# A change to a kernel

A Trainium2 kernel in raw Bass. Each change is traced through the code before it is run; then its result is given, and at the end why.

## The inputs

The reference program's inputs, by name, type and shape:

~~~text
x: float32 [8, 64, 512]
ctx_1024: float32 [8, 1601, 512]
mask_SxS2_ik0: int32 [64, 1601]
L0_xattn_Wq: float32 [512, 512]
L0_xattn_Wk: float32 [512, 512]
L0_xattn_Wv: float32 [512, 512]
L0_xattn_gru_wih: float32 [1536, 512]
L0_xattn_gru_whh: float32 [1536, 512]
L0_xattn_gru_bih: float32 [1536]
L0_xattn_gru_bhh: float32 [1536]
L0_xattn_slot_norm_w: float32 [512]
L0_xattn_input_norm_w: float32 [512]
L0_attn_ln_w: float32 [512]
L0_attn_ln_b: float32 [512]
L0_attn_A_log: float32 [512, 16]
L0_attn_B_mat: float32 [512, 16]
L0_attn_C_mat: float32 [512, 16]
L0_attn_D_vec: float32 [512]
L0_attn_out_w: float32 [512, 512]
L0_attn_out_b: float32 [512]
L0_attn_ln2_w: float32 [512]
L0_attn_ln2_b: float32 [512]
L0_attn_ffn1_w: float32 [2048, 512]
L0_attn_ffn1_b: float32 [2048]
L0_attn_ffn2_w: float32 [512, 2048]
L0_attn_ffn2_b: float32 [512]
L0_ffn_conv_w: float32 [512, 512, 3]
L0_ffn_conv_b: float32 [512]
L0_ffn_wqkv: float32 [1536, 512]
L0_ffn_bqkv: float32 [1536]
L0_ffn_wo: float32 [512, 512]
L0_ffn_bo: float32 [512]
L0_ffn_ln1_g: float32 [512]
L0_ffn_ln1_b: float32 [512]
L0_ffn_gate_w: float32 [512, 8]
L0_ffn_gate_b: float32 [8]
L0_ffn_w1: float32 [8, 512, 2048]
L0_ffn_b1: float32 [8, 2048]
L0_ffn_w2: float32 [8, 2048, 512]
L0_ffn_b2: float32 [8, 512]
L0_ffn_ln2_g: float32 [512]
L0_ffn_ln2_b: float32 [512]
L1_xattn_Wq: float32 [512, 512]
L1_xattn_bq: float32 [512]
L1_xattn_Wk: float32 [512, 512]
L1_xattn_bk: float32 [512]
L1_xattn_Wv: float32 [512, 512]
L1_xattn_bv: float32 [512]
L1_xattn_Wo: float32 [512, 512]
L1_xattn_bo: float32 [512]
L1_attn_Wq: float32 [512, 512]
L1_attn_bq: float32 [512]
L1_attn_Wk: float32 [512, 512]
L1_attn_bk: float32 [512]
L1_attn_Wv: float32 [512, 512]
L1_attn_bv: float32 [512]
L1_attn_Wo: float32 [512, 512]
L1_attn_bo: float32 [512]
L1_ffn_router_w: float32 [512, 8]
L1_ffn_w1: float32 [8, 512, 2048]
L1_ffn_w2: float32 [8, 2048, 512]
~~~

## The kernel

This version passes the check below. Parts that the changes do not touch are left out, as marked.

~~~python
import numpy as np
import concourse.bass as bass
from concourse import mybir
from contextlib import ExitStack, contextmanager
FP32, BF16, I32 = mybir.dt.float32, mybir.dt.bfloat16, mybir.dt.int32
FP32R = mybir.dt.float32r
ALU, ACT, AX = mybir.AluOpType, mybir.ActivationFunctionType, mybir.AxisListType
B, S, D = 8, 64, 512
T = B * S
P = 128
KC = D // P
M = 1601
MT = -(-M // P)
MP = MT * P
MLAST = M - (MT - 1) * P
HALF = [(0, 6), (6, MT - 6)]
# ... lines 17 to 47 left out
SQ = ["ident", "ones_d", "ones", "causal0", "causal1", "earlier", "rot"]
class Marks:
    def __init__(self):
        self.at, self.per = {}, {}
class Steps:
# ... lines 53 to 55 left out
    def load(self, key, name=None, by=16):
        self.count[key] = self.count.get(key, 0) + by
# ... lines 58 to 60 left out
    def step(self, name=None, by=1):
        return self.load(self.own_key, name, by)
    def same(self, name, other=None):
        self.new.at[name] = self.new.at[other] if other else (self.own_key, self.count[self.own_key], self.inside)
    def done(self, name, back=0):
        key, n, loop = self.marks.at.get(name, (self.own_key, 1, None))
        per, reps = self.marks.per.get((loop, key), (0, 1))
        if loop is None:
            return self.sems[key], n
        if loop == self.inside:
            assert n - per * back >= 0, (name, n, per)
            return self.sems[key], n - per * back + self.i * per
        return self.sems[key], n + per * (reps - 1)
    def last(self, *names, back=0):
        last = {}
        for name in names:
            key, n, _ = self.marks.at.get(name, (self.own_key, 1, None))
            if n >= last.get(key, (0, None))[0]:
# ... lines 79 to 81 left out
        self.new.at[name] = (key, self.count[key], loop)
    def own(self):
        n = self.count.get(self.own_key, 0)
        if self.inside is not None:
            n = n + self.i * self.marks.per.get((self.inside, self.own_key), (0, 1))[0]
        return self.sems[self.own_key], n
    @contextmanager
    def loop(self, eng, name, reps):
        before = dict(self.count)
# ... lines 91 to 94 left out
        for key, n in list(self.count.items()):
            per = n - before.get(key, 0)
# ... lines 97 to 104 left out
def build(nc, marks, new, t, stages=(1, 2, 3, 4, 5, 6)):
    ctx = ExitStack()
    with ctx:
# ... lines 108 to 113 left out
        X = sb("X", [P, KC, T])
        TS = [sb(f"T{k}", [P, KC, T]) for k in range(6)]
        ring = [sb(f"ring{s}", [P, KC, D]) for s in range(RING)]
        RA, RB, RC = (sb(n, [P, MT * D]) for n in ("RA", "RB", "RC"))
        n0 = HALF[0][1]
        CT = [RA[:, 0:KC * n0 * P].rearrange("p (c m) -> p c m", c=KC),
              RA[:, KC * n0 * P:KC * MP].rearrange("p (c m) -> p c m", c=KC)]
        CN = [RB[:, 0:n0 * D].rearrange("p (m d) -> p m d", d=D),
              RB[:, n0 * D:MT * D].rearrange("p (m d) -> p m d", d=D)]
# ... lines 123 to 127 left out
        C = {n: sq[:, k, :] for k, n in enumerate(SQ)}
# ... lines 129 to 131 left out
        kconv = sb("kconv", [P, KC, S])
        RN = sb("RN", [P, B, MT])
# ... lines 134 to 136 left out
        misc = sb("misc", [P, 512])
# ... lines 138 to 140 left out
        PTs = sb("PTs", [P, MT, P])
# ... lines 142 to 148 left out
        CL = [part("C_low0", "RA", 0, n0 * P), part("C_low1", "RA", n0 * P / D, HALF[1][1] * P)]
        CH = [part("C_high0", "T4", 0, n0 * P), part("C_high1", "T0", 0, HALF[1][1] * P)]
# ... lines 151 to 160 left out
        PS = ctx.enter_context(nc.psum_tensor("PS", [P, 8, 512], FP32))
# ... lines 162 to 189 left out
        slot, before, place = {}, {}, 0
        last = [None] * RING
        for name, tile in order:
# ... lines 193 to 199 left out
            else:
                slot[name] = OWN_SLOT.get(name, place % RING)
# ... lines 202 to 204 left out
        before_wk_high = before.get("s4.wo")
# ... lines 206 to 227 left out
        bank_reader = {}
        def linear_pe(pe, at, tag, terms, banks, outs, after=(), chunks=None):
            for due in at.last(*after):
                pe.wait_ge(*due)
            for n, oc in enumerate(outs):
                k = banks[n % len(banks)]
                if bank_reader.get(k):
# ... lines 235 to 255 left out
        def norm_var(pe, at, tag, squared):
            if bank_reader.get(6):
                pe.wait_ge(*at.done(bank_reader[6]))
            for c in range(KC):
                pe.wait_ge(*at.done(f"{tag}.square.{c}"))
                mm = pe.matmul(bank(6), C["ones_d"], squared[:, c, :], start=(c == 0), stop=(c == KC - 1))
            mm.then_inc(*at.step(f"{tag}.var"))
            bank_reader[6] = f"{tag}.root"
        def token_sums(pe, at, done, x, ready, cols):
            for c in range(KC):
                if c < len(ready):
                    pe.wait_ge(*at.done(ready[c]))
                for u in range(NTG):
                    mm = pe.matmul(PS[u * HD:(u + 1) * HD, 6, cols], C["ones_d"][:, 0:HD], x[:, c, u * P:(u + 1) * P],
                                   start=(c == 0), stop=(c == KC - 1))
            mm.then_inc(*at.step(done))
        def spread(k0):
            return PS[:, k0:k0 + NTG, 3 * P:4 * P]
        def by_group(a):
            return a.rearrange("p (u t) -> p u t", u=NTG)
        def spread_pe(pe, at, done, ready, x, k0):
            pe.wait_ge(*at.done(ready))
            for u in range(NTG):
                r = slice(u * HD, (u + 1) * HD)
                mm = pe.matmul(PS[:, k0 + u, 3 * P:4 * P], C["ident"][r, u * HD:u * HD + 1].broadcast_to([HD, P]), x[r, :], start=True, stop=True)
            mm.then_inc(*at.step(done))
        def norm_mean(pe, at, tag, x, after, k0=0):
            if bank_reader.get(6):
                pe.wait_ge(*at.done(bank_reader[6]))
            token_sums(pe, at, f"{tag}.mean", x, after, slice(0, P))
            for k in range(k0, k0 + NTG):
                if k != 6 and bank_reader.get(k):
# ... lines 288 to 292 left out
        def norm_scale(pe, at, tag, k0=0):
# ... lines 294 to 302 left out
        def norm_act(act, at, tag, eps, xc):
            act.activation(unread[:, :], C["ident"][:, 0:1], ACT.Sqrt).then_inc(*at.step())
# ... lines 305 to 308 left out
        def norm_centre(dve, at, tag, x, xc, k0=0):
# ... lines 310 to 312 left out
            for c in range(KC):
                dve.tensor_tensor(by_group(xc[:, c, :]), by_group(x[:, c, :]), spread(k0), ALU.subtract).then_inc(*at.step(f"{tag}.centred.{c}"))
        def norm_inverse(dve, at, tag):
            dve.wait_ge(*at.done(f"{tag}.root"))
            dve.reciprocal(RSTD, RSTD).then_inc(*at.step(f"{tag}.inverse"))
        def norm_apply(dve, at, tag, xc, y, w=None, b=None, k0=0):
            dve.wait_ge(*at.done(f"{tag}.scale"))
            for c in range(KC):
                if w:
                    op = dve.scalar_tensor_tensor(out=by_group(y[:, c, :]), in0=by_group(xc[:, c, :]), scalar=v(w, c), in1=spread(k0),
                                                    op0=ALU.mult, op1=ALU.mult)
                else:
                    op = dve.tensor_tensor(by_group(y[:, c, :]), by_group(xc[:, c, :]), spread(k0), ALU.mult)
# ... lines 326 to 330 left out
        def norm_dve(dve, at, tag, x, y, w=None, b=None, xc=None, k0=0):
# ... lines 332 to 334 left out
        def triple(pe, ps, high, w, c, oc, xh, xl, start, stop):
            a, b = high[:, c, oc * P:(oc + 1) * P], ring_part[slot[w]][:, c, oc * P:(oc + 1) * P]
            pe.matmul(ps, a, xh, start=start, stop=False)
            pe.matmul(ps, a, xl, start=False, stop=False)
            return pe.matmul(ps, b, xh, start=False, stop=stop)
        SL, SN, UP, RG, ZG = TS[0], TS[1], TS[2], TS[3], TS[4]
# ... lines 341 to 347 stand in the diff
        PAIRS = B // 2
        PBANK = (0, 1, 7, 0)
        GATES = (0, 2, 1)
# ... lines 351 to 357 stand in the diff
               for r in (RA, RB)]
        CN0 = RC[:, 0:MT * D].rearrange("p (m d) -> p m d", d=D)
        CN1 = [TS[k // 4][:, k % 4, :] for k in range(12, 24)] + [PR[:, 1, 0:D]]
        def cn(u, m):
            return CN1[m] if u else CN0[:, m, :]
        def pair(a, b):
# ... lines 364 to 367 left out
        def s1_pool(pool, at):
            def transposed(L, b, u, h):
                m0, n = HALF[h][0] * P, SCOLS[h][1][1]
                pool.dma_start(CT1[u][h][:, :, 0:n], t["ctxT"][b * 2 + u, :, :, m0:m0 + n])\
                    .then_inc(*at.load(f"ctxT_loaded{u}{h}", f"{L}.ct{h}.{u}.{b}"))
            def natural(L, b, u, h):
                m0, mt = HALF[h]
                if u == 0:
                    pool.dma_start(CN0[:, m0:m0 + mt - h, :], t["ctxN"][b * 2, :, m0:m0 + mt - h, :])\
                        .then_inc(*at.load(f"ctxN_loaded{u}{h}", f"{L}.cn{h}.{u}.{b}"))
                    if h:
                        pool.dma_start(CN0[0:MLAST, MT - 1, :], t["ctxN"][b * 2, 0:MLAST, MT - 1, :])\
# ... lines 380 to 385 left out
                if h:
                    pool.dma_start(CN1[MT - 1][0:MLAST, :], t["ctxN"][b * 2 + 1, 0:MLAST, MT - 1, :])\
                        .then_inc(*at.load(f"ctxN_loaded{u}{h}", f"{L}.cn{h}.{u}.{b}"))
            for x in (CN0[:, MT - 1, :], CN1[MT - 1], ss[:, M:MP]):
# ... lines 390 to 399 left out
            for it in range(3):
                L, N = f"s1.{it}", f"s1.{it + 1}"
                for b in range(PAIRS - 1):
# ... lines 403 to 411 left out
                for h in (0, 1):
                    pool.wait_ge(*at.done(f"{L}.U{h}.{PAIRS - 2}"))
                    for u in (0, 1):
                        natural(L, PAIRS - 1, u, h)
                if it == 2:
                    continue
                pool.wait_ge(*at.done(f"{L}.cn1.1.{PAIRS - 1}"))
                if it == 0:
                    pool.wait_ge(*at.done(f"s1.m{GATES[-1]}.stored"))
                for h in (0, 1):
                    pool.wait_ge(*at.done(f"{L}.S{h}.{PAIRS - 1}"))
                    transposed(N, 0, 1, h)
                for h in (0, 1):
                    pool.wait_ge(*at.done(f"{L}.U{h}.{PAIRS - 1}"))
# ... lines 426 to 432 left out
        def s1_pe(pe, at):
            def merged(j, kcs):
                g = GATES[j]
                for kc in kcs:
                    k = MBANK[j][kc]
                    if bank_reader.get(k):
# ... lines 439 to 449 left out
            def product(oc):
# ... lines 451 to 454 left out
                if bank_reader.get(k):
# ... lines 456 to 460 left out
            norm_mean(pe, at, "s1.ln", X, [], 2)
# ... lines 462 to 469 left out
            for it in range(3):
# ... lines 471 to 487 left out
                def transposes(b, h):
                    m0, mt = HALF[h]
# ... lines 490 to 492 left out
                    for k in (4, 5):
                        if bank_reader.get(k):
                            pe.wait_ge(*at.done(bank_reader[k]))
                        bank_reader[k] = f"{L}.st{h}.{b}"
                    for j in range(mt):
                        mm = pe.transpose(PS[:, 4 + j // 4, j % 4 * P:(j % 4 + 1) * P], ss[:, (m0 + j) * P:(m0 + j + 1) * P], C["ident"])
                    mm.then_inc(*at.step(f"{L}.T{h}.{b}"))
                def updates(b, h):
                    m0, mt = HALF[h]
                    pe.wait_ge(*at.done(f"{L}.ar{h}.{b}"))
                    for u in (0, 1):
                        pe.wait_ge(*at.done(f"{L}.cn{h}.{u}.{b}"))
                    if h == 0 and bank_reader.get(6):
                        pe.wait_ge(*at.done(bank_reader[6]))
                    for m in range(m0, m0 + mt):
                        for u in (0, 1):
# ... lines 509 to 521 stand in the diff
                        pe.wait_ge(*at.done(bank_reader[7]))
                    for c in range(KC):
                        mm = pe.transpose(PS[:, 7, c * P:(c + 1) * P], UN[:, c * P:(c + 1) * P], C["ident"])
                    mm.then_inc(*at.step(f"{L}.UT.{b}"))
                    bank_reader[7] = f"{L}.ut.{b}"
                if it:
                    pe.wait_ge(*at.done(f"{L}.G"))
                for oc in range(KC):
                    if bank_reader.get(oc):
# ... lines 531 to 542 left out
                def recurrent(k, between=None):
# ... lines 544 to 546 left out
                    for oc in range(KC):
                        if k == 1 and oc == 2:
                            turn(PAIRS - 1)
                        if oc == 1 and between:
                            between()
                        if first and bank_reader.get(banks + oc):
# ... lines 553 to 565 left out
                def ahead_of(b, between=None):
                    if b == PAIRS:
# ... lines 568 to 572 left out
                for b in range(PAIRS):
# ... lines 574 to 578 left out
                    elif it == 0 and b + 1 < PAIRS:
# ... lines 580 to 583 left out
                    elif it == 0:
# ... lines 585 to 588 left out
                        merged(2, (3,))
                        ahead_of(PAIRS)
                    else:
                        transposes(b, 0)
                        if b:
                            turn(b - 1)
# ... lines 595 to 601 stand in the diff
            def product_out(oc):
                act.wait_ge(*at.done(f"s1.G.{oc}"))
                act.activation(wt("s1.0.G")[:, oc, :], bank(PBANK[oc]), ACT.Copy, scale=v("slot_w", oc)).then_inc(*at.step(f"s1.G.{oc}.out"))
            def merged_out(j, kcs):
                g = GATES[j]
                for kc in kcs:
                    act.wait_ge(*at.done(f"s1.m{g}.{kc}"))
                    if j == 0:
                        act.wait_ge(*at.done("s1.0.qb.1"))
                    if j == 1:
                        act.wait_ge(*at.done(f"s1.m{GATES[0]}.stored"))
                    act.activation(SPARE[j][kc], bank(MBANK[j][kc]).rearrange("p (c k) -> p c k", c=KC), ACT.Copy,
                                   scale=v("in_w", kc)).then_inc(*at.step(f"s1.m{g}.{kc}.out"))
                    act.wait_ge(*at.own())
                    act.dma_start(scratch[1 + g][:, kc, :].rearrange("p (c k) -> p c k", c=KC), SPARE[j][kc])\
                        .then_inc(*at.load(f"merged_stored{g}", f"s1.m{g}.stored"))
            def q_out(L, oc):
                act.wait_ge(*at.done(f"{L}.q.{oc}"))
                act.activation(SN[:, oc, :], bank(oc), ACT.Copy, scale=inws[:, oc:oc + 1]).then_inc(*at.step(f"{L}.q.{oc}.out"))
# ... lines 621 to 626 stand in the diff
            def root(b):
                act.wait_ge(*at.done(f"s1.0.msq.{b}"))
                act.activation(ssq, ssq, ACT.Sqrt).then_inc(*at.step(f"s1.0.root.{b}"))
            act.activation(unread[:, :], C["ident"][:, 0:1], ACT.Sqrt).then_inc(*at.step())
            for c in range(KC):
# ... lines 632 to 639 left out
            for it in range(3):
                L = f"s1.{it}"
                if it:
                    act.activation(unread[:, :], C["ident"][:, 0:1], ACT.Sqrt).then_inc(*at.step())
# ... lines 644 to 650 left out
                if it:
                    act.wait_ge(*at.done(f"s1.{it - 1}.qb.{PAIRS - 1}"))
# ... lines 653 to 655 left out
                def scores_out(b, h):
                    m0, mt = HALF[h]
# ... lines 658 to 667 left out
                def exps(b, h):
                    m0, mt = HALF[h]
                    x = A_[:, m0:m0 + mt, :]
# ... lines 671 to 686 left out
                    root(0)
                scores_out(0, 0)
                scores_out(0, 1)
                for b in range(PAIRS):
                    if it == 0 and b:
# ... lines 692 to 704 stand in the diff
                    exps(b, 1)
                    if it == 0 and b == 0:
                        merged_out(0, range(KC))
                    if b + 1 < PAIRS:
                        scores_out(b + 1, 0)
                        scores_out(b + 1, 1)
                    if it == 0 and b == 1:
                        merged_out(1, (1, 2, 3))
                    if it == 0 and b == 2:
                        merged_out(2, (0, 1))
                    if b == PAIRS - 2:
# ... lines 716 to 720 left out
                updates_out(PAIRS - 1)
# ... lines 722 to 754 left out
        def diagonals_act(act, at, which):
            act.wait_ge(*at.done("s2.response"))
            for n in which:
# ... lines 758 to 760 left out
                for j in range(g * LAGS, (g + 1) * LAGS):
                    act.activation(diag(c, j), C["ident"], ACT.Copy, scale=kconv[:, c, j:j + 1]).then_inc(*at.step(f"s2.diag.{c}.{g}"))
        def response_dve(dve, at):
            dve.wait_ge(*at.done("s2.powers"))
            dve.tensor_reduce(kconv[:, :, :].rearrange("p c j -> p j c"), pw, AX.X, ALU.add).then_inc(*at.step())
            dve.wait_ge(*at.own())
            dve.tensor_tensor(kconv[:, :, 0:1], kconv[:, :, 0:1], vec[:, VAT["D"]:VAT["D"] + 4].unsqueeze(2), ALU.add).then_inc(*at.step("s2.response"))
            dve.wait_ge(*at.own())
        def s1_dve(dve, at):
            dve.tensor_tensor(bsum[:, :], vec[:, VAT["bih"]:VAT["bih"] + 12], vec[:, VAT["bhh"]:VAT["bhh"] + 12], ALU.add)\
                .then_inc(*at.step("s1.bsum"))
            dve.tensor_scalar(inws[:, :], vec[:, VAT["in_w"]:VAT["in_w"] + 4], D ** -0.5, None, ALU.mult)\
                .then_inc(*at.step("s1.inws"))
            norm_dve(dve, at, "s1.ln", X, SL, xc=SN, k0=2)
# ... lines 775 to 780 stand in the diff
                                             accum_out=ssq[:, 1, m:m + 1]).then_inc(*at.step())
            def inverse_rms(b):
                dve.wait_ge(*at.done(f"s1.0.ssq.{b}"))
                dve.wait_ge(*at.own())
                dve.tensor_scalar(ssq, ssq, 1.0 / D, 1e-6, ALU.mult, ALU.add).then_inc(*at.step(f"s1.0.msq.{b}"))
                dve.wait_ge(*at.done(f"s1.0.root.{b}"))
                dve.reciprocal(RN[:, 2 * b:2 * b + 2, :], ssq).then_inc(*at.step())
                dve.wait_ge(*at.own())
            def grouped(a):
                return a.rearrange("p m (u k) -> p (m u) k", u=2)
            def scale_of(b, h):
                m0, mt = HALF[h]
                return RN[:, 2 * b:2 * b + 2, m0:m0 + mt].rearrange("p u m -> p m u").unsqueeze(3).broadcast_to([P, mt, 2, S])
            def spread(a, mt):
                return a[:, 0:2 * mt].unsqueeze(2).broadcast_to([P, 2 * mt, S])
            for it in range(3):
                L = f"s1.{it}"
                dve.wait_ge(*at.done(f"{L}.rms.root"))
                dve.reciprocal(rstd[:, :], rstd[:, :]).then_inc(*at.step())
                dve.wait_ge(*at.own())
                def slots(b):
# ... lines 802 to 805 left out
                    dve.tensor_tensor(QP, pair(SN, b), rstd[:, b * P:(b + 1) * P].unsqueeze(1).broadcast_to([P, KC, P]), ALU.mult)\
                        .then_inc(*at.step(f"{L}.qb.{b}"))
                def shifted(b, h):
                    m0, mt = HALF[h]
                    x, mx = A_[:, m0:m0 + mt, :], stat[h]
                    dve.wait_ge(*at.done(f"{L}.T{h}.{b}"))
                    dve.tensor_tensor(x.rearrange("p m (u k) -> p m u k", u=2),
                                      PS[:, 4:6, :].rearrange("p a n -> p (a n)")[:, 0:mt * P].rearrange("p (m u k) -> p m u k", u=2, k=S),
                                      scale_of(b, h), ALU.mult).then_inc(*at.step(f"{L}.st{h}.{b}"))
                    dve.wait_ge(*at.own())
                    dve.tensor_reduce(mx[:, 0:2 * mt], grouped(x), AX.X, ALU.max).then_inc(*at.step())
                    dve.wait_ge(*at.own())
                    dve.tensor_tensor(grouped(x), grouped(x), spread(mx, mt), ALU.subtract).then_inc(*at.step(f"{L}.sub{h}.{b}"))
                def below_maxima(b, h):
                    m0, mt = HALF[h]
                    x, mx = A_[:, m0:m0 + mt, :], stat[h]
                    raw = PS[:, 4:6, :].rearrange("p a n -> p (a n)")[:, 0:mt * P].rearrange("p (g k) -> p g k", k=S)
                    dve.wait_ge(*at.done(f"{L}.T{h}.{b}"))
                    dve.tensor_reduce(mx[:, 0:2 * mt], raw, AX.X, ALU.max).then_inc(*at.step())
                    dve.wait_ge(*at.own())
                    dve.tensor_tensor(grouped(x), raw, spread(mx, mt), ALU.subtract).then_inc(*at.step(f"{L}.st{h}.{b}"))
                def scaled(b, h):
                    m0, mt = HALF[h]
                    y = A_[:, m0:m0 + mt, :].rearrange("p m (u k) -> p m u k", u=2)
                    dve.wait_ge(*at.own())
                    dve.tensor_tensor(y, y, scale_of(b, h), ALU.mult).then_inc(*at.step(f"{L}.sub{h}.{b}"))
                def weights(b, h):
                    m0, mt = HALF[h]
                    x, sm = A_[:, m0:m0 + mt, :], stat[2 + h]
                    dve.wait_ge(*at.done(f"{L}.exp{h}.{b}"))
                    dve.tensor_reduce(sm[:, 0:2 * mt], grouped(x), AX.X, ALU.add).then_inc(*at.step())
                    dve.wait_ge(*at.own())
                    dve.reciprocal(sm[:, 0:2 * mt], sm[:, 0:2 * mt]).then_inc(*at.step())
                    dve.wait_ge(*at.own())
                    if h:
                        if it == 0 and b == 0:
# ... lines 842 to 858 stand in the diff
                    if b:
                        dve.wait_ge(*at.done(f"{L}.UT.{b - 1}"))
                    dve.tensor_scalar(UN, bank(6), rden, None, ALU.mult).then_inc(*at.step(f"{L}.un.{b}"))
                def low(k):
                    w = f"{L}.{GRU[k][0]}"
                    dve.wait_ge(*at.done(w + ".high"))
# ... lines 865 to 873 left out
                    below_maxima(0, 0)
                    below_maxima(0, 1)
                for b in range(PAIRS):
                    for h in (0, 1):
                        if it == 0:
# ... lines 879 to 884 stand in the diff
                        slots(b + 2)
                    if b == PAIRS - 2:
                        if it == 0:
                            dve.wait_ge(*at.done(f"s1.m{GATES[1]}.stored"))
                        for c in range(KC):
# ... lines 890 to 892 left out
                    if b + 1 < PAIRS:
# ... lines 894 to 901 left out
                normalise(PAIRS - 1)
# ... lines 903 to 907 left out
                for c in range(KC):
                    dve.wait_ge(*at.done(f"{L}.gh.{c}"))
                    dve.wait_ge(*at.done(f"{L}.r.{c}.out"))
                    dve.scalar_tensor_tensor(out=UP[:, c, :], in0=bank(4 + c), scalar=v("bhh", 8 + c), in1=RG[:, c, :],
                                             op0=ALU.add, op1=ALU.mult).then_inc(*at.step(f"{L}.gh.{c}.out"))
# ... lines 913 to 921 left out
                for c in range(KC):
                    dve.wait_ge(*at.done(f"{L}.n.{c}"))
                    dve.tensor_tensor(RG[:, c, :], SL[:, c, :], UP[:, c, :], ALU.subtract).then_inc(*at.step())
                    if it == 2:
                        dve.tensor_tensor(X[:, c, :], X[:, c, :], UP[:, c, :], ALU.add).then_inc(*at.step())
                for c in range(KC):
                    dve.wait_ge(*at.done(f"{L}.z.{c}.out"))
                    dve.wait_ge(*at.own())
                    dve.tensor_tensor(RG[:, c, :], RG[:, c, :], ZG[:, c, :], ALU.mult).then_inc(*at.step())
                    dve.wait_ge(*at.own())
                    if it == 2:
                        dve.tensor_tensor(X[:, c, :], X[:, c, :], RG[:, c, :], ALU.add).then_inc(*at.step(f"x1.{c}"))
# ... lines 934 to 939 left out
        def expert_pe(pe, at, tag, w, ahead=None, between=None, turned={}):
# ... lines 941 to 953 left out
            def output(s, k):
                pe.wait_ge(*at.done(w(k) + ".low"))
                for oc in range(KC):
                    if s == 0 and bank_reader.get(4 + oc):
# ... lines 958 to 976 left out
        def expert_high(act, at, w, k, ahead=None):
# ... lines 978 to 987 left out
        def expert_act(act, at, tag, w, func, bias, raw, made, ahead=None, w_ahead=None, between=None):
# ... lines 989 to 1012 left out
        def expert_dve(dve, at, tag, w, raw, made, between=None):
# ... lines 1014 to 1038 left out
        def s2_pool(pool, at):
            pool.wait_ge(*at.done("s2.decay"))
            pool.tensor_tensor(pw[:, 0], abc[:, 1], abc[:, 2], ALU.mult).then_inc(*at.step())
            for j in range(1, S):
                pool.wait_ge(*at.own())
                pool.tensor_tensor(pw[:, j], pw[:, j - 1], abc[:, 0], ALU.mult).then_inc(*at.step("s2.powers"))
            expert_low(pool, at, FFN, 0)
        def s2_pe(pe, at):
            norm_mean(pe, at, "s2.ln", X, chunk_steps("x1.") if 1 in stages else ["x"])
            norm_squares(pe, at, "s2.ln", TS[5])
            for k in range(4, 8):
                if k != 6 and bank_reader.get(k):
# ... lines 1051 to 1055 left out
            for c in CONV_PE:
                if bank_reader.get(c):
# ... lines 1058 to 1089 left out
        def s2_dve(dve, at):
            if 1 not in stages:
                response_dve(dve, at)
            norm_centre(dve, at, "s2.ln", X, R2)
            norm_inverse(dve, at, "s2.ln")
            dve.wait_ge(*at.own())
            dve.tensor_tensor(RSTD2, RSTD, RSTD, ALU.mult).then_inc(*at.step())
            dve.wait_ge(*at.own())
            dve.tensor_tensor(RSTD2, RSTD2, PS[:, 6, P:2 * P], ALU.mult).then_inc(*at.step("s2.ln1.var"))
            dve.wait_ge(*at.done("s2.ln1.root"))
            dve.reciprocal(RSTD2, RSTD2).then_inc(*at.step())
            dve.wait_ge(*at.own())
            dve.tensor_tensor(RSTD2, RSTD2, RSTD, ALU.mult).then_inc(*at.step("s2.ln1.inverse"))
            norm_apply(dve, at, "s2.ln1", R2, N2, "ln_w", "ln_b")
            for c, b0, b1 in dve_shares:
                dve.tensor_scalar(Y2[:, c, b0 * S:b1 * S], N2[:, c, b0 * S:b1 * S], kconv[:, c, 0:1], None, ALU.mult).then_inc(*at.step("s2.conv"))
            for j in range(1, S):
                for c, b0, b1 in dve_shares:
                    dve.wait_ge(sems["vector_done"], at.count["vector_done"] - len(dve_shares) + 1)
                    dve.scalar_tensor_tensor(out=y[:, c, b0:b1, j:S], in0=xn[:, c, b0:b1, 0:S - j], scalar=kconv[:, c, j:j + 1],
                                                 in1=y[:, c, b0:b1, j:S], op0=ALU.mult, op1=ALU.add).then_inc(*at.step("s2.conv"))
# ... lines 1111 to 1120 left out
            for c in range(KC):
                dve.tensor_tensor(X[:, c, :], X[:, c, :], R2[:, c, :], ALU.add).then_inc(*at.step())
            expert_dve(dve, at, "s2.ffn", FFN, TS[3], 1)
            for c in range(KC):
                dve.wait_ge(*at.done(f"s2.ffn.y{c}"))
                dve.wait_ge(*at.own())
                dve.scalar_tensor_tensor(out=X[:, c, :], in0=bank(4 + c), scalar=v("ffn2_b", c), in1=X[:, c, :],
# ... lines 1128 to 1139 left out
        def scores_pe(pe, at, tag, Q, K, bp):
            if bp:
                pe.wait_ge(*at.done(f"{tag}.raw{bp - 1}"))
            else:
                for k in range(G):
                    if bank_reader.get(k):
# ... lines 1146 to 1155 left out
        def values_of(pe, at, tag, V, bp):
            for g in range(KC):
# ... lines 1158 to 1160 left out
                if bank_reader.get(k):
                    pe.wait_ge(*at.done(bank_reader[k]))
                for a in range(G):
                    mm = pe.transpose(PS[:, k, a * P:(a + 1) * P], probs[bp % 2][:, G * a + g, :], C["ident"])
                mm.then_inc(*at.step(f"{tag}.T{bp}.{g}"))
                bank_reader[k] = f"{tag}.T{bp}.{g}.out"
            if bank_reader.get(7):
# ... lines 1168 to 1190 left out
        def attn_dve(dve, at, tag, O, mask, values):
            def maxima(bp):
# ... lines 1193 to 1197 left out
                if mask:
# ... lines 1199 to 1201 left out
                    dve.tensor_reduce(m, x, AX.X, ALU.max).then_inc(*at.step())
# ... lines 1203 to 1205 left out
                dve.tensor_reduce(m.rearrange("p (a g) -> p a g", a=G), ps, AX.X, ALU.max).then_inc(*at.step())
# ... lines 1207 to 1210 left out
            def normalise(bp):
                x, sm = raw5[bp % 2], sums[bp % 2]
                dve.wait_ge(*at.done(f"{tag}.exp{bp}"))
                dve.tensor_reduce(sm, x, AX.X, ALU.add).then_inc(*at.step())
                dve.wait_ge(*at.own())
                dve.reciprocal(sm, sm).then_inc(*at.step())
# ... lines 1217 to 1221 left out
                for u in (0, 1):
                    r = slice(u * S, (u + 1) * S)
                    dve.tensor_tensor(probs[bp % 2][r, :, r], x[r, :, :], sm[r, :].unsqueeze(2).broadcast_to([S, H, S]), ALU.mult).then_inc(*at.step(f"{tag}.p{bp}"))
# ... lines 1225 to 1238 left out
        def values_pe(pe, at, tag, w, x, banks, tts=range(T // P)):
            for tt in tts:
                k = banks[tt % len(banks)]
                if bank_reader.get(k):
# ... lines 1243 to 1251 left out
        def values_dve(dve, at, tag, V, bias, banks, tts=range(T // P)):
# ... lines 1253 to 1269 left out
        def gate_pe(pe, at, tag, x, w, ready, k):
            if bank_reader.get(k):
# ... lines 1272 to 1278 left out
        def gate_turn_pe(pe, at, tag, k):
            pe.wait_ge(*at.done(f"{tag}.sums.out"))
            pe.transpose(PS[:, k, P:2 * P], MEAN, C["ident"]).then_inc(*at.step(f"{tag}.logits"))
# ... lines 1282 to 1290 left out
        def gate_dve(dve, at, tag, bias, k):
# ... lines 1292 to 1295 left out
            dve.tensor_reduce(gst[:, 0:4], ga, AX.X, ALU.max).then_inc(*at.step())
# ... lines 1297 to 1299 left out
            dve.tensor_reduce(gst[:, 4:8], ga, AX.X, ALU.add).then_inc(*at.step())
            dve.wait_ge(*at.own())
            dve.reciprocal(gst[:, 4:8], gst[:, 4:8]).then_inc(*at.step())
            dve.wait_ge(*at.own())
            dve.tensor_tensor(ga, ga, bc(gst[:, 4:8]), ALU.mult).then_inc(*at.step(f"{tag}.probs"))
# ... lines 1305 to 1312 left out
        def linear3_pe(pe, at, tag, w, banks):
            pe.wait_ge(*at.done(w + ".low"))
            for oc in range(KC):
                if bank_reader.get(banks[oc]):
# ... lines 1317 to 1343 left out
        def s3_pe(pe, at):
            norm_mean(pe, at, "s3.ln", X, chunk_steps("s2.ffn.y", ".out") if 2 in stages else ["x"])
            norm_squares(pe, at, "s3.ln", TS[5])
            bank_reader.update({k: "s3.ln.centred.3" for k in range(KC)})
            for k in (4, 5, 7):
                if bank_reader.get(k):
# ... lines 1350 to 1352 left out
            for oc in range(KC):
                if bank_reader.get(oc):
# ... lines 1355 to 1389 left out
            def gates_turned():
                pe.wait_ge(*at.done("s3.moe0.h1.3.out"))
                pe.wait_ge(*at.done("s3.g.probs"))
                for tt in range(4):
                    mm = pe.transpose(PS[0:E_, 3, tt * P:(tt + 1) * P], ga[:, tt, :], C["ident"])
# ... lines 1395 to 1428 left out
        def s3_dve(dve, at):
# ... lines 1430 to 1433 left out
            norm_centre(dve, at, "s3.ln", X, TS[0])
            norm_inverse(dve, at, "s3.ln")
            dve.wait_ge(*at.done("s3.ln.scale"))
            for c in range(KC):
                dve.tensor_tensor(by_group(TS[0][:, c, :]), by_group(TS[0][:, c, :]), spread(4), ALU.mult).then_inc(*at.step(f"s3.ln.done.{c}"))
# ... lines 1439 to 1458 left out
            for i in range(E_):
# ... lines 1460 to 1463 left out
                for c in range(KC):
# ... lines 1465 to 1467 left out
                    dve.scalar_tensor_tensor(out=to[:, c, :], in0=bank(4 + c), scalar=v("b2", 4 * i + c), in1=PB[:, i, :],
                                             op0=ALU.add, op1=ALU.mult).then_inc(*at.step(f"{L}.y{c}.out"))
# ... lines 1470 to 1479 left out
            for c in range(KC):
                dve.tensor_tensor(X[:, c, :], X[:, c, :], acc[:, c, :], ALU.add).then_inc(*at.step(f"x3.{c}"))
            at.same("x3")
        KT = RC[:, 0:KC * MP].rearrange("p (g m) -> p g m", g=KC)
        VT = RB[:, 0:MT * D].rearrange("p (m d) -> p m d", d=D)
# ... lines 1485 to 1493 left out
        TG = [(k, min(4, MT - k)) for k in range(0, MT, 4)]
# ... lines 1495 to 1502 left out
        M1 = (M - HALF[1][0] * P + 1) // 2 * 2
        KCOLS = [[(0, n0 * S), (n0 * S, n0 * P)], [(0, HALF[1][1] * S), (HALF[1][1] * S, M1)]]
        def s4_pool(pool, at):
# ... lines 1506 to 1508 left out
            for b in range(B):
                N, L = f"s4.{b}", f"s4.{b - 1}"
                m0, mt = HALF[0]
# ... lines 1512 to 1520 left out
                m0, mt = HALF[1]
# ... lines 1522 to 1524 left out
        def s4_pe(pe, at):
            norm_pe(pe, at, "s4.ln", X, chunk_steps("x3.") if 3 in stages else ["x"])
# ... lines 1527 to 1550 left out
            def vals(b, h, js):
                N = f"s4.{b}"
                m0, mt = HALF[h]
                for j in js:
                    if j >= 2:
                        pe.wait_ge(*at.done(f"{N}.V{h}.{j - 2}.out"))
                    elif h:
                        pe.wait_ge(*at.done(f"{N}.V0.{HALF[0][1] - 2 + j}.out"))
# ... lines 1559 to 1584 left out
            def transposes(b, g, k, q):
# ... lines 1586 to 1591 left out
                else:
                    free = f"{N}.t{s - 3}.out" if s >= 3 else f"{N}.V1.{HALF[1][1] - 1}.out"
                    for due in at.last(free, *([f"{N}.p{g}.{q}"] if k == 0 else [])):
                        pe.wait_ge(*due)
                for j in range(n):
                    mm = pe.transpose(PS[:, TBANK[s % 3], j * P:(j + 1) * P], prob[2 * (g % 2) + q][:, (m0 + j) * P:(m0 + j + 1) * P], C["ident"])
                mm.then_inc(*at.step(f"{N}.t{s}"))
            def values(b, g, k):
# ... lines 1600 to 1606 left out
                for j in range(n):
                    for q in (0, 1):
                        f = (2 * g + q) * S
                        mm = pe.matmul(PS[q * S:(q + 1) * S, 6, 0:P], VT[:, m0 + j, f:f + S], turned[(s + q) % 4][:, j, :],
                                       start=(m0 + j == 0), stop=(m0 + j == MT - 1))
                mm.then_inc(*at.step(f"{N}.v{g}.{k}"))
            keys(0, 0)
            for b in range(B):
                vals(b, 0, range(HALF[0][1]))
# ... lines 1616 to 1620 left out
                vals(b, 1, range(4, HALF[1][1]))
# ... lines 1622 to 1652 left out
        def s4_act(act, at):
# ... lines 1654 to 1662 left out
            def keys_out(b, h):
                N = f"s4.{b}"
                m0, mt = HALF[h]
# ... lines 1666 to 1693 left out
        def s4_dve(dve, at):
# ... lines 1695 to 1699 left out
            dve.tensor_scalar(maskneg[:, :], keep, -NEG, NEG, ALU.mult, ALU.add).then_inc(*at.step())
            dve.tensor_reduce(flag, keep, AX.X, ALU.max).then_inc(*at.step("s4.flag"))
            norm_dve(dve, at, "s4.ln", X, N4, xc=N4)
# ... lines 1703 to 1717 left out
            def normalise(b, g, q):
                x, sm = prob[2 * (g % 2) + q], total4[g % 2][q]
                dve.wait_ge(*at.done(f"s4.{b}.exp{g}.{q}"))
                dve.reciprocal(sm, sm).then_inc(*at.step())
                dve.wait_ge(*at.own())
                dve.tensor_scalar(x, x, sm, flag, ALU.mult, ALU.mult).then_inc(*at.step(f"s4.{b}.p{g}.{q}"))
            def values_in(b, h, js):
                N = f"s4.{b}"
                m0, mt = HALF[h]
# ... lines 1727 to 1742 left out
            for b in range(B):
# ... lines 1744 to 1746 left out
                values_in(b, 0, range(HALF[0][1]))
# ... lines 1748 to 1756 left out
                values_in(b, 1, range(6, HALF[1][1]))
# ... lines 1758 to 1773 left out
            for c in range(KC):
                dve.wait_ge(*at.done(f"s4.wo_.{c}"))
                dve.scalar_tensor_tensor(out=X[:, c, :], in0=bank(c), scalar=v("bo4", c), in1=X[:, c, :],
# ... lines 1777 to 1780 left out
        def rotate_pe(pe, at, tag, x, of, cs, k0):
            for c in cs:
                pe.wait_ge(*at.done(f"{of}.{c}.out"))
                if bank_reader.get(k0 + c):
                    pe.wait_ge(*at.done(bank_reader[k0 + c]))
                pe.matmul(bank(k0 + c), C["rot"], x[:, c, :], start=True, stop=True).then_inc(*at.step(f"{tag}.{c}"))
                bank_reader[k0 + c] = f"{tag}.{c}.out"
        def rotate_dve(dve, at, tag, x, tmp, banks):
            for c in range(KC):
                dve.wait_ge(*at.done(f"{tag}.{c}"))
                dve.tensor_tensor(tmp[:, c, :], bank(banks[c]), trig[:, 1, :], ALU.mult).then_inc(*at.step(f"{tag}.{c}.out"))
                dve.tensor_tensor(x[:, c, :], x[:, c, :], trig[:, 0, :], ALU.mult).then_inc(*at.step())
# ... lines 1793 to 1801 left out
        def s5_pe(pe, at):
            norm_pe(pe, at, "s5.ln", X, chunk_steps("s4.wo_.", ".out") if 4 in stages else ["x"])
# ... lines 1804 to 1977 left out
        def s6_dve(dve, at):
# ... lines 1979 to 1986 left out
            dve.tensor_reduce(gst[:, 0:4], ga, AX.X, ALU.max).then_inc(*at.step())
# ... lines 1988 to 1990 left out
            dve.scalar_tensor_tensor(out=val, in0=val, scalar=-128.0, in1=iota_e, op0=ALU.mult, op1=ALU.add).then_inc(*at.step())
            dve.wait_ge(*at.own())
            dve.tensor_reduce(idx6, val, AX.X, ALU.min).then_inc(*at.step())
# ... lines 1994 to 2001 left out
            dve.tensor_scalar(slot6, idx6, float(CAP), 128.0 * CAP, ALU.mult, ALU.add).then_inc(*at.step())
            dve.wait_ge(*at.own())
            dve.wait_ge(*at.done("s6.pos"))
            dve.tensor_tensor(val, POS6, oh, ALU.mult).then_inc(*at.step("s6.pos.out"))
            dve.wait_ge(*at.own())
            dve.tensor_reduce(pos6, val, AX.X, ALU.add).then_inc(*at.step())
            dve.wait_ge(*at.own())
            dve.tensor_scalar(over6, pos6, float(CAP), 16384.0, ALU.is_ge, ALU.mult).then_inc(*at.step())
# ... lines 2010 to 2016 left out
            dve.tensor_reduce(gst[:, 4:8], ga, AX.X, ALU.add).then_inc(*at.step())
            dve.wait_ge(*at.own())
            dve.reciprocal(gate6, gst[:, 4:8]).then_inc(*at.step())
            dve.wait_ge(*at.own())
            for tt in range(4):
                dve.tensor_scalar(SELG[:, tt, :], SELR[:, tt, :].bitcast(FP32), gate6[:, tt:tt + 1], None, ALU.mult).then_inc(*at.step("s6.selg"))
# ... lines 2023 to 2025 left out
            def add_part(j):
                for dc in range(KC):
# ... lines 2028 to 2030 left out
                    dve.tensor_tensor(X[:, dc, :], X[:, dc, :], bank(5 + (4 + 4 * j + dc) % 3), ALU.add).then_inc(*at.step(f"s6.part{j}.{dc}.out"))
# ... lines 2032 to 2043 left out
        def _(sync):
# ... lines 2045 to 2080 left out
            for c in range(KC):
                sync.wait_ge(*at.done(f"s6.part{E_ // 2 - 1}.{c}.out"))
                sync.dma_start(t["out"][:, c, :], X[:, c, :]).then_inc(*at.load("out_stored", "stored"))
# ... lines 2084 to 2095 left out
        def _(act):
            at = Steps(sems, "scalar_done", marks, new)
            act.wait_ge(*at.done("x"))
            act.activation(rstd[:, 2 * P:2 * P + 1], C["ident"][:, 0:1], ACT.Copy).then_inc(*at.step(by=AHEAD))
# ... lines 2100 to 2103 left out
        def _(pe):
# ... lines 2105 to 2107 left out
            pe.matmul(bank(7, 1), C["ident"], C["ident"][:, 0:1], start=True, stop=True).then_inc(*at.step(by=AHEAD))
# ... lines 2109 to 2112 left out
        def _(dve):
            at = Steps(sems, "vector_done", marks, new)
            dve.wait_ge(*at.done("x"))
            dve.tensor_copy(idb[:, :], C["ident"]).then_inc(*at.step("idb", AHEAD))
# ... lines 2117 to 2188 left out
~~~

## The check

Each version is built for the chip and then run in the instruction-level simulator with its race detector on. The run must end, and the outputs must be finite and agree with the reference within bounds. A version can fail by a data race, a semaphore race, a deadlock, NaN or inf, wrong values, a read of memory that it has not written, or a refusal by the build. The simulator fills memory that was never written with NaN and refuses most reads of bytes that still belong to an earlier tile.

## Change 1, to the kernel above

~~~diff
--- before.py
+++ after.py
@@ -341,7 +341,6 @@
         ss = PR[:, 0, :]
         A_ = PTs[:, :, :]
         UN = PR[:, 1, 2 * D:3 * D]
-        asum = [kconv[:, :, :].rearrange("p c s -> p (c s)")[:, h * P:(h + 1) * P] for h in (0, 1)]
         stat = [misc[:, 16 * k:16 * k + 16] for k in range(4)]
         ssq = misc[:, 128:160].rearrange("p (u m) -> p u m", u=2)[:, :, 0:MT]
         rden = misc[:, 160:161]
@@ -351,7 +350,6 @@
         GRU = [("whh0", "r", 0, True, False), ("whh2", "gh", 4, True, True), ("wih0", "r", 0, False, True),
                ("wih2", "gx", 0, True, True), ("whh1", "z", 4, True, False), ("wih1", "z", 4, False, True)]
         SCOLS = [[(0, n0 * S), (n0 * S, n0 * P)], [(0, HALF[1][1] * S), (HALF[1][1] * S, M - n0 * P)]]
-        DBANK = [1] * (PAIRS - 1) + [5]
         MBANK = [(7, 4, 5, 7), (4, 5, 7, 4), (4, 5, 0, 7)]
         QP = PR[:, 1, D:2 * D].rearrange("p (c k) -> p c k", c=KC)
         CT1 = [[r[:, 0:KC * n0 * P].rearrange("p (c m) -> p c m", c=KC), r[:, KC * n0 * P:KC * MP].rearrange("p (c m) -> p c m", c=KC)]
@@ -509,13 +507,16 @@
                             mm = pe.matmul(PS[u * S:(u + 1) * S, 6, :], A_[:, m, u * S:(u + 1) * S], cn(u, m), start=(m == 0), stop=(m == MT - 1))
                     mm.then_inc(*at.step(f"{L}.U{h}.{b}"))
                     bank_reader[6] = f"{L}.un.{b}"
-                def totals(b):
-                    k = DBANK[b]
-                    pe.wait_ge(*at.done(bank_reader[k]))
-                    for h in (0, 1):
-                        mm = pe.matmul(PS[:, k, 448:449], asum[h], C["ones"][:, 0:1], start=(h == 0), stop=(h == 1))
-                    mm.then_inc(*at.step(f"{L}.den.{b}"))
-                    bank_reader[k] = f"{L}.rd.{b}"
+                def totals(b, h):
+                    m0, mt = HALF[h]
+                    if h == 0 and bank_reader.get(7):
+                        pe.wait_ge(*at.done(bank_reader[7]))
+                    for m in range(m0, m0 + mt):
+                        for u in (0, 1):
+                            mm = pe.matmul(PS[u * S:(u + 1) * S, 7, 0:1], A_[:, m, u * S:(u + 1) * S], ssq[:, u, m:m + 1],
+                                           start=(m == 0), stop=(m == MT - 1))
+                    mm.then_inc(*at.step(f"{L}.den{h}.{b}"))
+                    bank_reader[7] = f"{L}.rd.{b}"
                 def turn(b):
                     pe.wait_ge(*at.done(f"{L}.un.{b}"))
                     if bank_reader.get(7):
@@ -595,7 +596,7 @@
                         ahead_of(b + 1, lambda: transposes(b, 1))
                     for h in (0, 1):
                         updates(b, h)
-                    totals(b)
+                        totals(b, h)
                 for k in range(1, len(GRU)):
                     recurrent(k)
         def s1_act(act, at):
@@ -621,6 +622,8 @@
             def squares(b, h):
                 m0, mt = HALF[h]
                 act.wait_ge(*at.done(f"s1.0.cn{h}.0.{b}"))
+                if b:
+                    act.wait_ge(*at.done(f"s1.0.den{h}.{b - 1}"))
                 for m in range(m0, m0 + mt):
                     act.activation(unused[m % 2], cn(0, m), ACT.Square, accum_out=ssq[:, 0, m:m + 1]).then_inc(*at.step(f"s1.0.ssq.{b}"))
                     act.wait_ge(sems["scalar_done"], at.count["scalar_done"] - 1)
@@ -692,13 +695,13 @@
                         squares(b, 0)
                     if b:
                         updates_out(b - 1)
+                    if it == 0 and b == 1:
+                        merged_out(1, (0,))
                     if it == 0 and b == PAIRS - 1:
                         merged_out(2, (2,))
                     if it == 0 and b:
                         squares(b, 1)
                         root(b)
-                    if it == 0 and b == 1:
-                        merged_out(1, (0,))
                     if it == 0 and b == PAIRS - 1:
                         merged_out(2, (3,))
                     exps(b, 0)
@@ -775,6 +778,8 @@
             def squares(b, h):
                 m0, mt = HALF[h]
                 dve.wait_ge(*at.done(f"s1.0.cn{h}.1.{b}"))
+                if b:
+                    dve.wait_ge(*at.done(f"s1.0.den{h}.{b - 1}"))
                 for m in range(m0, m0 + mt):
                     dve.wait_ge(*at.own())
                     dve.scalar_tensor_tensor(out=unused[2], in0=cn(1, m), scalar=1.0, in1=cn(1, m), op0=ALU.mult, op1=ALU.mult,
@@ -842,17 +847,17 @@
                             dve.wait_ge(*at.done("consts"))
                         dve.tensor_scalar(sm[:, 2 * mt - 2:2 * mt], sm[:, 2 * mt - 2:2 * mt], row("in_last", 1), None, ALU.mult).then_inc(*at.step())
                         dve.wait_ge(*at.own())
-                    dve.tensor_tensor(grouped(x), grouped(x), spread(sm, mt), ALU.mult).then_inc(*at.step())
+                    sm2 = sm[:, 0:2 * mt].rearrange("p (m u) -> p m u", u=2)
+                    dve.tensor_tensor(sm2, sm2, RN[:, 2 * b:2 * b + 2, m0:m0 + mt].rearrange("p u m -> p m u"), ALU.mult).then_inc(*at.step())
                     dve.wait_ge(*at.own())
-                    if b and h == 0:
-                        dve.wait_ge(*at.done(f"{L}.den.{b - 1}"))
-                    dve.tensor_reduce(asum[h], x.rearrange("p m k -> p k m"), AX.X, ALU.add).then_inc(*at.step())
+                    dve.tensor_tensor(grouped(x), grouped(x), spread(sm, mt), ALU.mult).then_inc(*at.step(f"{L}.ar{h}.{b}"))
+                def roots_again(b):
                     dve.wait_ge(*at.own())
-                    y = x.rearrange("p m (u k) -> p m u k", u=2)
-                    dve.tensor_tensor(y, y, scale_of(b, h), ALU.mult).then_inc(*at.step(f"{L}.ar{h}.{b}"))
+                    dve.reciprocal(ssq, RN[:, 2 * b:2 * b + 2, :]).then_inc(*at.step())
+                    dve.wait_ge(*at.own())
                 def normalise(b):
-                    dve.wait_ge(*at.done(f"{L}.den.{b}"))
-                    dve.tensor_scalar(rden, PS[:, DBANK[b], 448:449], 1e-6, None, ALU.add).then_inc(*at.step(f"{L}.rd.{b}"))
+                    dve.wait_ge(*at.done(f"{L}.den1.{b}"))
+                    dve.tensor_scalar(rden, PS[:, 7, 0:1], 1e-6, None, ALU.add).then_inc(*at.step(f"{L}.rd.{b}"))
                     dve.wait_ge(*at.own())
                     dve.reciprocal(rden, rden).then_inc(*at.step())
                     dve.wait_ge(*at.own())
@@ -879,6 +884,8 @@
                             scaled(b, h)
                         else:
                             shifted(b, h)
+                    if it:
+                        roots_again(b)
                     weights(b, 0)
                     weights(b, 1)
                     if b + 2 < PAIRS:
~~~

### Trace

1. The hunks, in order.
 - `asum` (views of `kconv`) and `DBANK` (banks 1,1,1,5) go.
 - PE `totals(b)` becomes `totals(b, h)`. It multiplies `A_` by `ssq` into `PS[u*S:(u+1)*S, 7, 0:1]`, steps `den{h}.{b}`, and sets `bank_reader[7]` to `rd.{b}`.
 - The call moves inside the `h` loop, after each `updates`.
 - ACT and DVE `squares` wait on `den{h}.{b-1}`.
 - ACT `merged_out(1, (0,))` moves before `squares(1, 1)` and `root(1)`.
 - DVE `weights` folds `RN` into `sm` and drops the `asum` reduction and the full-size scaling.
 - `roots_again(b)` refills `ssq` from `RN`. `normalise` reads bank 7.

2. Algebra. M=1601 gives MT=13, HALF=[(0,6),(6,7)], MLAST=65. Formerly the denominator was the sum of normalised weights and `A_` was then multiplied by `RN`. Now `sm2 *= RN`, so `A_` holds w·RN, and the matmul contracts it with `ssq`. In trip 0 `ssq` is sqrt(mean square + 1e-6), and `RN` is its reciprocal. The product w·RN·ssq is w, up to rounding. The 1e-6 is still added in `normalise`.

3. Layout of `sm2`. `grouped` orders columns as (m u), and `sm[:, 0:2*mt]` is split as "p (m u)". `RN[:, 2b:2b+2, m0:m0+mt]` rearranged to "p m u" has the same [128, mt, 2] shape. Width is 12 or 14 of the 16 columns of `stat`. For h=1 the last two columns are masked first by `row("in_last", 1)`. Could a huge `RN` give 0·inf on padding rows? The epsilon is inside the root, so `RN` is at most 1000 where the context row is zero. The pool code's loop over `(CN0[:, MT - 1, :], CN1[MT - 1], ...)` names exactly those tiles, though its body is left out. The product is 0.

4. Matmul shapes. The stationary operand is `A_[:, m, u*S:(u+1)*S]`, [128,64]. The moving operand is `ssq[:, u, m:m+1]`, [128,1]. The output is [64,1]. `ssq` is a view of `misc` in SBUF, and index m reaches 12 within 13. The removed matmul also had one moving column. The dtype declarations are left out.

5. Accumulation in bank 7. u=0 writes partitions 0-63 and u=1 writes 64-127, both with `start` at m=0. Does the second start erase the first? The Trainium skill's PSUM page limits the clearing to the bank and the 32-partition quadrants written, so the two groups are apart. Between `totals(b,0)` and `totals(b,1)` only `updates(b,1)` runs, on bank 6. m=0 starts, m=12 stops, and the sum is carried from m=5 to m=6 intact.

6. Who else touches bank 7? `turn`, and `merged` through MBANK values 7. `totals(b,0)` waits on `bank_reader[7]`. Afterwards the reader is `rd.{b}`, stepped by the DVE read `PS[:, 7, 0:1]`, which waits `den1.{b}`. `turn(b)` waits `un.{b}`, later on DVE, and also the bank's reader. For b=3, `turn(3)` runs inside `recurrent(1)` at oc=2, under the same waits. No read meets a PE write in bank 7.

7. WAR on `ssq`, trip 0. PE reads of half h are ended by `den{h}.{b}`. ACT writes `ssq[:,0,m]` of pair b+1 after that wait, and DVE writes `ssq[:,1,m]` likewise. The whole-buffer `tensor_scalar` in `inverse_rms(b+1)` waits `ssq.{b+1}`, whose last increments follow ACT's wait on `den1.{b}`. RAW: PE waits `ar0.{b}`; the RN that scores and weights use comes from the reciprocal, which waited for `root.{b}`. The order holds transitively.

8. WAR on `ssq`, trips 1 and 2. `roots_again(b)` overwrites all of `ssq` and waits only on DVE's own count. Is `den1.{b-1}` known by then? The normalise calls are in omitted lines, except the last. On ACT, `updates_out(b-1)` comes before `exps(b, 0)`. It reads the result of `turn(b-1)`, which waits `un.{b-1}` from `normalise(b-1)`, and `weights(b,0)` waits `exp0.{b}`. Were `normalise(b-1)` behind `weights(b,0)`, the old kernel would have hung. Nothing stands between `roots_again(b)` and `weights(b,0)`, so `normalise(b-1)`, which waits `den1.{b-1}`, precedes both. For b=0, `normalise(PAIRS - 1)` of the previous trip does it.

9. Same-engine hazards in DVE. `roots_again` waits own, writes, and waits own. In `weights`, the `sm2` multiply follows an own wait in both branches and is followed by another before `spread(sm, mt)` is read. The final write of `A_` steps `ar{h}.{b}`, which `updates` waits on, and `totals` follows on PE. `A_` is not changed after that step.

10. Do the new waits in `squares` close a cycle? Both functions already wait `cn{h}.{u}.{b}`, and the printed pool code waits `U{h}.{PAIRS - 2}` before the last pair's natural loads. `den{h}` is the next PE work after `U{h}`. The only extra condition is the bank 7 reader in `totals(b,0)`.

11. Bank 7 readers in trip 0.
 - b=0: if gate 0 is in bank 7, its reader is `merged_out(0, range(KC))`, issued on ACT after `exps(0,1)` and ahead of `squares(1,0)`, so it does not wait for `den0.0`.
 - b=1: gate j=1, kc=2 uses bank 7. Its reader follows `exps(1,1)` and `scores_out(2, ...)`; the scores come from `ahead_of(b + 1, ...)`-style work before `updates`.
 - b=3: j=2, kc=3 uses bank 7. `merged_out(2, (3,))` is after `squares(3,1)`, which waits only `den1.2`, from the previous PE pair.

 The exact PE placement of the j=1 pieces is left out. A cycle would need j=1, kc=2 before `totals(0,0)`, and no printed line puts it there.

12. The moved `merged_out(1, (0,))`. It still follows `updates_out(0)`, which needs UT.0, hence U1.0 and both den steps of pair 0. Its bank is 4, and its PE producer needs that bank's previous reader, a `st` step from `below_maxima`. That function uses no `RN` and so does not itself need `root(1)`. The calls sit in omitted lines, but its split from `scaled` keeps RN out of the path. The store into `SPARE[1][0]` still waits for `m0.stored`.

13. Removed parts. `asum` was the only user of the `den.{b-1}` wait in `weights`. Without it `kconv` is simply untouched here. Banks 1 and 5 lose the `rd` reader along with the access it protected; `bank_reader` then keeps the earlier reader, which is the right one to wait for.

14. Weighing. No certain fault was found. The riskiest new access is `roots_again` overwriting `ssq` while PE may still read it; it is closed by `dve.wait_ge(*at.done(f"{L}.den1.{b}"))` in `normalise`, forced ahead of `weights(b,0)` by the ACT chain of step 8. The remaining risk is a deadlock through bank 7 in the unprinted PE order. The forecast is that the version passes.

Verdict before the run: it passes the check (chance of passing: 80 in 100).

### Result

The version passed the check. It also gave the right result on a Trainium2 chip.

## Why change 1 passed

A near version failed with a data race:

~~~text
RaceCondition: Single-core race (core 0)
WRITE(misc) without proper synchronization with prior op READ(misc) which is PE instruction #183, but this WRITE is only synchronized with PE instructions through #182.
Prior Instruction I-3865 :  PE Matmult wait:S[scalar_done]>=142 out=[dt.float32@PS_set+3584:[[4096, 64], [1, 1]]] in=[dt.float32@misc_set+128:[[512, 128], [1, 1]], dt.float32@PTs_set:[[1664, 128], [1, 64]]] start_tensor_calc=True stop_tensor_calc=False tile_size=(128, 64) tile_position=(0, 0) 
[cut]
~~~

From that version to this one:

~~~diff
--- before.py
+++ after.py
@@ -623,4 +623,6 @@
                 m0, mt = HALF[h]
                 act.wait_ge(*at.done(f"s1.0.cn{h}.0.{b}"))
+                if b:
+                    act.wait_ge(*at.done(f"s1.0.den{h}.{b - 1}"))
                 for m in range(m0, m0 + mt):
                     act.activation(unused[m % 2], cn(0, m), ACT.Square, accum_out=ssq[:, 0, m:m + 1]).then_inc(*at.step(f"s1.0.ssq.{b}"))
@@ -777,4 +779,6 @@
                 m0, mt = HALF[h]
                 dve.wait_ge(*at.done(f"s1.0.cn{h}.1.{b}"))
+                if b:
+                    dve.wait_ge(*at.done(f"s1.0.den{h}.{b - 1}"))
                 for m in range(m0, m0 + mt):
                     dve.wait_ge(*at.own())
~~~

`ssq` used to be read by ACT and DVE only. After the change, PE reads it as the moving operand of `totals`, so the next pair's writes to it need an order behind PE. The place most likely to break is `squares(b, h)` for `b` above 0. There, at h=0, ACT writes `ssq[:, 0, m:m + 1]` while `totals(b - 1, 0)` may still be pending. The existing waits on `cn{h}` say that the context has loaded; since the pool waits `U{h}` before it reloads (printed for the last pair), they order PE through `U{h}` at most, not through `den{h}`. Of the added `wait_ge(*at.done(f"s1.0.den{h}.{b - 1}"))` in both functions, ACT's supplies the order.

The near version lacks exactly those waits. Its message names a PE Matmult reading `misc_set+128`, which is `ssq` column u=0, m=0. The output is `PS_set+3584`, or 7·512, bank 7, with `start_tensor_calc=True`: the first matmul of a `totals(b, 0)`. The write is synchronized only through PE #182, one short of #183. The message does not name the writer; likely it is ACT's `accum_out` in `squares`, since DVE's `squares` starts at column 144.

In trips 1 and 2, `roots_again` rewrites `ssq`. `normalise` waits `den1.{b}` for it, though most of its calls are left out. The rule, that two engines touching the same bytes, at least one of them writing, need synchronization between them, is in the message and in the Trainium skill's overview.

The trace in hindsight. Step 7 decided it: `den{h}` orders both `squares` writers behind PE.

Step 6 is incomplete: "`turn`, and `merged` through MBANK values 7" omits `product`, since `PBANK = (0, 1, 7, 0)` also uses bank 7, and the `gh` and `z` products of `recurrent`, which `GRU` puts from bank 4 up: DVE reads `gh` from `bank(4 + c)`, so bank 7 at c=3.

Step 11 is false in "which waits only `den1.2`": `squares(3, 1)` also waits `s1.0.cn1.0.3`, and `root(3)` then waits `s1.0.msq.3` before `merged_out(2, (3,))`.

Steps 8 and 12 rest on the left-out body of `updates_out`. Step 12's "a `st` step" and step 11's PE placement rest on left-out lines too.

The pass settles the deadlock doubt about bank 7 and the moved `merged_out`. The near message shows float32 operands, the dtype that step 4 left open. Step 14 ranked `roots_again` riskiest; the near version failed at step 7's access.

To carry over. When a change makes another engine read a small statistics buffer, list every later writer of that buffer and check that each waits, directly or through another engine, for the new reader's own step or a later one of that engine, since waits on loaded input may not cover it.
